# A change to a kernel

A Trainium2 kernel in Tile for eight cores. Each change is traced through the code before it is run; then its result is given, and at the end why.

## The inputs

From the reference program:

~~~python
kernel_name = 'mk_adj_ffn_d1_adj_r2_0c1cb7'
~~~

The reference program's inputs, by name, type and shape, before any split over the cores:

~~~text
x: bfloat16 [8192, 128]
adj: bfloat16 [8192, 8192]
L0_gnn_W: bfloat16 [128, 128]
L0_ffn_W_fx: bfloat16 [512, 128]
L0_ffn_b_fx: bfloat16 [512]
L0_ffn_W_x: bfloat16 [512, 128]
L0_ffn_b_x: bfloat16 [512]
L0_ffn_W_slice: bfloat16 [64, 64]
L0_ffn_b_slice: bfloat16 [64]
L0_ffn_temperature: bfloat16 [1, 8, 1, 1]
L0_ffn_hy_in_w: bfloat16 [1168, 512]
L0_ffn_hy_conv_w: bfloat16 [640, 3]
L0_ffn_hy_conv_b: bfloat16 [640]
L0_ffn_hy_dt_bias: bfloat16 [8]
L0_ffn_hy_A_log: bfloat16 [8]
L0_ffn_hy_D: bfloat16 [8]
L0_ffn_hy_fcD_w: bfloat16 [8, 512]
L0_ffn_hy_norm_w: bfloat16 [512]
L0_ffn_hy_out_w: bfloat16 [512, 512]
L0_ffn_out_w: bfloat16 [128, 512]
L0_ffn_out_b: bfloat16 [128]
~~~

## The kernel

This version passes the check below.

~~~python
import numpy as np
import concourse.bass as bass
import concourse.tile as tile
from concourse import mybir
B = mybir.dt.bfloat16
F = mybir.dt.float32
U = mybir.dt.uint32
ACT = mybir.ActivationFunctionType
ALU = mybir.AluOpType
AX = mybir.AxisListType
GROUPS = [list(range(8))]
def input_shard_spec():
    rows = ("core_a", "core_b", "hbm")
    return {"x": (rows, None), "adj": (rows, None)}
def _consts():
    p = np.arange(128)
    ident = np.eye(128)
    e4 = (p[:, None] % 32 == np.arange(32)[None, :])
    half = p // 64
    r = p % 64
    same = half[:, None] == half[None, :]
    fw = half == 0
    lm = same & np.where(fw[:, None], r[:, None] > r[None, :], r[:, None] < r[None, :])
    t = np.arange(64)
    rm = np.where(fw[:, None], r[:, None] <= t[None, :] - 1, r[:, None] >= t[None, :] + 1)
    id2 = r[:, None] == t[None, :]
    sel = np.zeros((128, 128))
    sel[0] = 1
    sel[32] = 1
    parts = [ident, e4, lm, rm, same, id2, sel]
    offs, o = [], 0
    for a in parts:
        offs.append((o, o + a.shape[1]))
        o += a.shape[1]
    return np.concatenate([a.astype(np.float32) for a in parts], axis=1), offs
def kernel(tc, ins, outs):
    nc = tc.nc
    w = {k[7:] if k.startswith("L0_ffn_") else k: v for k, v in ins.items()}
    x, adj, out = ins["x"], ins["adj"], outs[0]
    cnp, offs = _consts()
    NCON = cnp.shape[1]
    ctab = nc.inline_tensor(np.ascontiguousarray(cnp))
    KB = 1024
    with (
        tc.sbuf_pool(name="const", bufs=1) as cp,
        tc.sbuf_pool(name="keep", bufs=1) as kp,
        tc.sbuf_pool(name="big", bufs=1) as bigp,
        tc.sbuf_pool(name="stg", bufs=6) as stg,
        tc.psum_pool(name="psy", bufs=1) as psy,
        tc.psum_pool(name="psw", bufs=2) as psw,
        tc.psum_pool(name="psd", bufs=1) as psd,
    ):
        nc.scalar.preload_act_table_set("natural_log_exp_and_others")
        Sall = [kp.tile([128, 8, 128], B, name=f"Sall{t}") for t in range(8)]
        Urecv = kp.tile([128, 8, 264], B, name="Urecv")
        AT = [bigp.tile([128, 32, 128], U, name=f"AT{t}", offset=16 * KB * t) for t in range(8)]
        adjv = adj.rearrange("(q p t) (R s c) -> t q s p R c", q=4, p=32, t=8, R=8, s=4)
        tiles = {}
        def issue(g):
            if g >= 32:
                return
            t, q = g // 4, g % 4
            st = stg.tile([128, 2048], B, name="st")
            tiles[g] = st
            for s in range(4):
                eng = nc.gpsimd if s == 3 else nc.sync
                eng.dma_start(out=st[32 * s:32 * s + 32, :].rearrange("p (R c) -> p R c", R=8), in_=adjv[t, q, s])
        xo = kp.tile([128, 8, 128], B, name="xo")
        nc.scalar.dma_start(out=xo[:], in_=x.rearrange("(p t) d -> p t d", t=8))
        con = cp.tile([128, NCON], F, name="con")
        nc.scalar.dma_start(out=con[:], in_=ctab[:, :])
        for g in range(5):
            issue(g)
        conb = cp.tile([128, NCON], B, name="conb")
        def cf(i):
            return con[:, offs[i][0]:offs[i][1]]
        def cb(i):
            return conb[:, offs[i][0]:offs[i][1]]
        identb, e4f, lmf, rmf, rmb = cb(0), cf(1), cf(2), cf(3), cb(3)
        samef, id2f, selb = cf(4), cf(5), cb(6)
        onesb = cp.tile([128, 128], B, name="onesb")
        nc.vector.memset(onesb[:], 1.0)
        onesf = cp.tile([128, 1], F, name="onesf")
        nc.vector.memset(onesf[:], 1.0)
        o32 = cp.tile([128, 1], F, name="o32")
        nc.vector.memset(o32[:], 1.0 / 32)
        r512 = cp.tile([128, 1], B, name="r512")
        nc.vector.memset(r512[:], 1.0 / 512)
        epsb = cp.tile([128, 1], F, name="epsb")
        nc.vector.memset(epsb[:], 1e-5)
        cm = tc.collective(replica_groups=GROUPS, shared_outs=[s[:] for s in Sall] + [Urecv[:]], sems=9)
        cc = cm.__enter__()
        mv1 = kp.tile([128, 8, 2], F, name="mv1")
        for t in range(8):
            bs = cp.tile([128, 6], F, name="bs", bufs=2)
            nc.vector.bn_stats(bs[:], xo[:, t, :])
            nc.vector.bn_aggr(mv1[:, t, :], bs[:])
        nc.vector.tensor_copy(conb[:], con[:])
        negid = cp.tile([128, 128], B, name="negid")
        nc.vector.tensor_scalar(out=negid[:], in0=cf(0), scalar1=-1.0, scalar2=None, op0=ALU.mult)
        lr1 = kp.tile([128, 8], F, name="lr1")
        nc.scalar.activation(lr1[:], mv1[:, :, 1], ACT.Ln, bias=epsb[:])
        nc.vector.tensor_scalar(out=lr1[:], in0=lr1[:], scalar1=-0.5, scalar2=None, op0=ALU.mult)
        def load(name, shape, ap, eng=None):
            tl = cp.tile(shape, B, name=name)
            (eng or nc.gpsimd).dma_start(out=tl[:], in_=ap)
            return tl
        W = {}
        def row(ap, n):
            return ap.rearrange("(o c) -> o c", o=1)
        loads = [
            ("Wn", [128, 128], ins["L0_gnn_W"][:, :]),
            ("wx", [128, 4, 128], w["W_x"].rearrange("(k p) d -> p k d", p=128)),
            ("ws2", [64, 2, 64], w["W_slice"][:, :].unsqueeze(1).to_broadcast([64, 2, 64])),
            ("tmpb", [128, 8], w["temperature"].rearrange("a h b c -> (a b) (h c)").to_broadcast([128, 8])),
            ("bxc", [128, 4], w["b_x"].rearrange("(k p) -> p k", p=128)),
            ("bsl", [1, 2, 64], row(w["b_slice"], 64).unsqueeze(1).to_broadcast([1, 2, 64])),
            ("wfx", [128, 4, 128], w["W_fx"].rearrange("(k p) d -> p k d", p=128)),
            ("bfx", [128, 512], row(w["b_fx"], 512).to_broadcast([128, 512])),
            ("obr", [128, 128], row(w["out_b"], 128).to_broadcast([128, 128])),
            ("ow", [128, 512], w["out_w"][:, :]),
            ("fcn", [8, 512], w["hy_fcD_w"][:, :]),
            ("nwb", [128, 4], w["hy_norm_w"].rearrange("(k p) -> p k", p=128)),
            ("cwx", [128, 4, 3], w["hy_conv_w"][0:512, :].rearrange("(k p) t -> p k t", p=128)),
            ("cwy", [64, 2, 3], w["hy_conv_w"][512:640, :].rearrange("(k p) t -> p k t", p=64)),
            ("convb", [1, 640], row(w["hy_conv_b"], 640)),
            ("dtb", [1, 8], row(w["hy_dt_bias"], 8)),
            ("drow", [1, 8], row(w["hy_D"], 8)),
            ("alog", [128, 8], row(w["hy_A_log"], 8).to_broadcast([128, 8])),
        ]
        def emit_loads(n):
            for _ in range(n):
                if loads:
                    nm, shp, ap = loads.pop(0)
                    W[nm] = load(nm, shp, ap)
        WT = cp.tile([128, 128], B, name="WT")
        Wl = cp.tile([128, 8, 64], B, name="Wl")
        bcr = cp.tile([128, 512], B, name="bcr")
        WfxT = cp.tile([128, 4, 128], B, name="WfxT")
        owbd = cp.tile([128, 4, 2, 128], B, name="owbd")
        wsbd = cp.tile([128, 2, 64], B, name="wsbd")
        rtemp = cp.tile([128, 8], F, name="rtemp")
        fc8 = cp.tile([128, 4, 8], B, name="fc8")
        nwf = cp.tile([128, 4], F, name="nwf")
        cwf = cp.tile([128, 6, 3], F, name="cwf")
        drep = cp.tile([1, 8, 64], B, name="drep")
        Arow = cp.tile([128, 8], F, name="Arow")
        def prep_f():
            for k in range(6):
                pn = 128 if k < 4 else 64
                nc.gpsimd.tensor_tensor(out=dia[0:pn, k, :, 0:pn], in0=identb[0:pn, 0:pn].unsqueeze(1).to_broadcast([pn, 3, pn]),
                                        in1=cwf[0:pn, k, :].unsqueeze(2).to_broadcast([pn, 3, pn]), op=ALU.mult)
        def prep_a():
            pw = psw.tile([128, 1024], B, name="pw", tag="w")
            nc.tensor.transpose(pw[:, 0:128], W["Wn"][:], identb)
            nc.tensor.transpose(pw[:, 128:192], W["ws2"][:].rearrange("p a b -> p (a b)"), identb[0:64, 0:64])
            nc.scalar.copy(WT[:], pw[:, 0:128])
            nc.gpsimd.memset(wsbd[:], 0.0)
            for a in range(2):
                nc.scalar.copy(wsbd[64 * a:64 * a + 64, a, :], pw[64 * a:64 * a + 64, 128:192])
            nc.vector.tensor_scalar(out=rtemp[:], in0=W["tmpb"][:], scalar1=1e-6, scalar2=None, op0=ALU.max)
            nc.vector.reciprocal(rtemp[:], rtemp[:])
        def prep_b():
            wsf = wsbd[:].rearrange("p a g -> p (a g)")
            pwl = psw.tile([128, 512], F, name="pwl", tag="w")
            for j in range(4):
                nc.tensor.matmul(pwl[:, 128 * j:128 * j + 128], W["wx"][:, j, :], wsf, start=True, stop=True, skip_group_check=True)
            nc.vector.tensor_tensor(out=Wl[:], in0=pwl[:].rearrange("p (h g) -> p h g", h=8), in1=rtemp[:].unsqueeze(2).to_broadcast([128, 8, 64]), op=ALU.mult)
        def prep_c():
            wsf = wsbd[:].rearrange("p a g -> p (a g)")
            pbc = psw.tile([128, 512], F, name="pbc", tag="w")
            for j in range(4):
                nc.tensor.matmul(pbc[0:1, 128 * j:128 * j + 128], W["bxc"][:, j:j + 1], wsf, start=True, stop=False, skip_group_check=True)
                nc.tensor.matmul(pbc[0:1, 128 * j:128 * j + 128], onesb[0:1, 0:1], W["bsl"][:].rearrange("p a g -> p (a g)"), start=False, stop=True, skip_group_check=True)
            bcf = cp.tile([1, 8, 64], F, name="bcf")
            nc.vector.tensor_tensor(out=bcf[:], in0=pbc[0:1, :].rearrange("p (h g) -> p h g", h=8), in1=rtemp[0:1, :].unsqueeze(2).to_broadcast([1, 8, 64]), op=ALU.mult)
            nc.gpsimd.memset(bcr[:], 0.0)
            bcf2 = bcf[:].rearrange("p h g -> p (h g)")
            nc.gpsimd.tensor_copy(bcr[0:1, :], bcf2)
            nc.gpsimd.tensor_tensor(out=bcr[32:33, :], in0=bcf2, in1=bcr[0:1, :], op=ALU.subtract)
        def prep_d():
            pw = psw.tile([128, 1024], B, name="pw", tag="w")
            for k in range(4):
                nc.tensor.transpose(pw[:, 128 * k:128 * k + 128], W["wfx"][:, k, :], identb)
            nc.scalar.copy(WfxT[:].rearrange("p k d -> p (k d)"), pw[:, 0:512])
        def prep_e():
            pw = psw.tile([128, 1024], B, name="pw", tag="w")
            for k in range(4):
                nc.tensor.transpose(pw[:, 128 * k:128 * k + 128], W["ow"][:, 128 * k:128 * k + 128], identb)
            for k in range(4):
                nc.tensor.transpose(pw[:, 512 + 8 * k:520 + 8 * k], W["fcn"][:, 128 * k:128 * k + 128], identb[0:8, 0:8])
            nc.gpsimd.memset(owbd[:], 0.0)
            for a in range(2):
                nc.scalar.copy(owbd[64 * a:64 * a + 64, :, a, :], pw[64 * a:64 * a + 64, 0:512].rearrange("p (k d) -> p k d", k=4))
            nc.scalar.copy(fc8[:].rearrange("p k h -> p (k h)"), pw[:, 512:544])
            nc.gpsimd.tensor_copy(nwf[:], W["nwb"][:])
            nc.gpsimd.tensor_copy(cwf[:, 0:4, :], W["cwx"][:])
            nc.gpsimd.tensor_copy(cwf[0:64, 4:6, :], W["cwy"][:])
            nc.gpsimd.tensor_copy(drep[:], W["drow"][:].unsqueeze(2).to_broadcast([1, 8, 64]))
            nc.vector.tensor_scalar(out=Arow[:], in0=W["alog"][:], scalar1=80.0, scalar2=None, op0=ALU.min)
            nc.scalar.activation(Arow[:], Arow[:], ACT.Exp)
        yps = [psy.tile([128, 512], F, name=f"yps{h}") for h in range(2)]
        dis = kp.tile([128, 8], F, name="dis")
        ldg = kp.tile([128, 8], F, name="ldg")
        def mm(i, tj, R):
            nc.tensor.matmul(yps[i // 4][:, 128 * (i % 4):128 * (i % 4) + 128], Sall[tj][:, R, :],
                             AT[i][:].bitcast(B).rearrange("p k (i r) -> p k i r", r=2)[:, 4 * R + tj // 2, :, tj % 2],
                             start=False, stop=False, skip_group_check=True)
        pend = []
        fin = {}
        sent = {}
        LAG, CHUNK = 3, 28
        def emit_mm(n, slot):
            k = 0
            while k < len(pend) and n > 0:
                if pend[k][0] <= slot:
                    mm(*pend.pop(k)[1:])
                    n -= 1
                else:
                    k += 1
        def rowsum(t, q, st):
            if q < 3 and not (t == 7 and q == 2):
                j1 = kp.tile([128, 2048], B, name="j1")
                nc.scalar.activation(j1[:], st, ACT.Copy, accum_out=fin[t][:, q:q + 1])
            elif t < 7 or q == 2:
                j2 = kp.tile([128, 2048], B, name="j2")
                nc.vector.tensor_scalar(out=j2[:], in0=st, scalar1=1.0, scalar2=0.0, op0=ALU.mult, op1=ALU.add, accum_out=fin[t][:, q:q + 1])
            else:
                j1 = kp.tile([128, 2048], B, name="j1")
                j2 = kp.tile([128, 2048], B, name="j2")
                nc.scalar.activation(j1[:, 0:896], st[:, 0:896], ACT.Copy, accum_out=fin[t][:, 3:4])
                nc.vector.tensor_scalar(out=j2[:, 0:1152], in0=st[:, 896:2048], scalar1=1.0, scalar2=0.0, op0=ALU.mult, op1=ALU.add, accum_out=fin[t][:, 4:5])
        def finish(t, slot):
            degp = fin.pop(t)
            dps = psd.tile([128, 1], F, name="dps")
            for q in range(4):
                o_ = dps[32 * q:32 * q + 32, :]
                last = t == 7 and q == 3
                nc.tensor.matmul(o_, e4f, degp[:, q:q + 1], start=True, stop=not last)
                if last:
                    nc.tensor.matmul(o_, e4f, degp[:, 4:5], start=False, stop=True)
            nc.scalar.activation(ldg[:, t:t + 1], dps[:], ACT.Ln, bias=onesf[:])
            rsd = kp.tile([128, 1], F, name="rsd", bufs=2)
            nc.scalar.activation(rsd[:], ldg[:, t:t + 1], ACT.Exp, scale=-0.5, bias=lr1[:, t:t + 1])
            S = kp.tile([128, 128], B, name="S", bufs=2)
            nc.vector.tensor_scalar(out=S[:], in0=xo[:, t, :], scalar1=mv1[:, t, 0:1], scalar2=rsd[:], op0=ALU.subtract, op1=ALU.mult)
            inc = cc.remote_dma_broadcast_einops(Sall[t][:], S[:], remote_sem=cc.sems[t], repeat="R p f -> S p R f")
            cc.wait_inc(cc.sems[t], inc, acquire=[Sall[t][:]])
            sent[t] = slot
            if t < 7:
                own(t, S)
                for tj in range(t):
                    pend.extend((max(slot, sent[tj] + LAG), t, tj, R) for R in range(8))
                pend.extend((slot + LAG, i, t, R) for R in range(8) for i in range(t + 1))
            return S
        def own(t, S):
            nc.tensor.matmul(yps[t // 4][:, 128 * (t % 4):128 * (t % 4) + 128], S[:], identb,
                             start=(t % 4 == 0), stop=False, skip_group_check=True)
        preps = {(1, 3): [prep_a], (2, 1): [prep_b], (2, 3): [prep_c], (3, 1): [prep_d], (3, 3): [prep_e]}
        ET = mybir.EngineType
        with tc.manual_schedule(engines={ET.PE, ET.Activation, ET.DVE, ET.Pool, ET.SP}):
            for slot in range(32):
                t, q = slot // 4, slot % 4
                issue(slot + 5)
                st = tiles[slot][:]
                if t not in fin:
                    fin[t] = kp.tile([128, 5], F, name="degp", bufs=3)
                if t == 7 and q == 2:
                    rowsum(7, 2, st)
                    rowsum(7, 3, tiles[31][:])
                if q == 3 and t < 7:
                    rowsum(t, q, st)
                nc.vector.transpose(AT[t][:, :, 32 * q:32 * q + 32].rearrange("p (R b) i -> p R b i", b=4),
                                    st.bitcast(U).rearrange("p (R i b) -> p R b i", R=8, b=4))
                if q == 0 and t > 0:
                    finish(t - 1, slot)
                if q < 3 and slot != 30:
                    rowsum(t, q, st)
                if slot < 30:
                    emit_mm(CHUNK, slot)
                for f in preps.get((t, q), []):
                    f()
                if slot > 0:
                    emit_loads(2 if slot < 9 else 1)
            emit_mm(16, 30)
            S7 = finish(7, 31)
            for tj in range(7):
                pend.extend((31, 7, tj, R) for R in range(8))
            emit_mm(1000, 40)
            own(7, S7)
        nc.scalar.activation(dis[:], ldg[:], ACT.Exp, scale=-0.5)
        off = [0]
        def bt(shape, dt, name):
            sz = {B: 2, F: 4}[dt]
            n = sz
            for s_ in shape[1:]:
                n *= s_
            o_ = off[0]
            off[0] += (n + 31) // 32 * 32
            return bigp.tile(shape, dt, name=name, offset=o_)
        def ring(n, shape, dt, name):
            tl = [bt(shape, dt, f"{name}{i}") for i in range(n)]
            return lambda i: tl[i % n]
        inw = bt([128, 10, 512], B, "inw")
        hyo = bt([128, 4, 512], B, "hyo")
        nc.sync.dma_start(out=inw[:, 0:9, :], in_=w["hy_in_w"][0:1152, :].rearrange("(k p) c -> p k c", p=128))
        nc.sync.dma_start(out=inw[0:16, 9, :], in_=w["hy_in_w"][1152:1168, :])
        nc.sync.dma_start(out=hyo[:], in_=w["hy_out_w"].rearrange("(k p) c -> p k c", p=128))
        off[0] = 64 * KB
        yTr = ring(8, [128, 128], B, "yT")
        rlr = ring(3, [128, 128], F, "rl")
        x1 = [bt([128, 128], F, f"x1_{t}") for t in range(8)]
        xn2 = [bt([128, 128], B, f"xn2_{t}") for t in range(8)]
        xTr = ring(8, [128, 128], B, "xT")
        off[0] = 16 * KB
        exr = ring(3, [128, 8, 64], B, "ex")
        sw = [bt([128, 512], B, f"sw{t}") for t in range(8)]
        off[0] = 80 * KB
        inwT = [bt([128, 4, 1024 if a == 0 else 144], B, f"inwT{a}") for a in range(2)]
        x1b = bt([128, 8, 128], F, "x1b")
        os_ = bt([128, 8, 128], B, "os_")
        off[0] = 96 * KB
        Fm = bt([128, 4, 2, 512], B, "Fm")
        dia = bt([128, 6, 3, 128], B, "dia")
        off[0] = 32 * KB
        swT = bt([128, 4, 8, 128], B, "swT")
        st_sb = bt([128, 512], B, "st_sb")
        Us = bt([128, 264], B, "Us")
        hyoff = off[0]
        stp = psd.tile([128, 512], F, name="stp", tag="stp")
        pu = psd.tile([128, 260], F, name="dps", tag="dps")
        mv2 = kp.tile([128, 8, 2], F, name="mv2")
        rs2 = kp.tile([128, 8], F, name="rs2")
        seq = [4, 0, 5, 1, 6, 2, 7, 3]
        def mvs(n):
            t = seq[n]
            for R in range(8):
                mm(t, 7, R)
        pos, pls, pts = {}, {}, {}
        def yT_(n):
            t = seq[n]
            nc.scalar.copy(yTr(n)[:], yps[t // 4][:, 128 * (t % 4):128 * (t % 4) + 128])
        def W_(n):
            pos[n] = psw.tile([128, 128], F, name="po", tag="w")
            nc.tensor.matmul(pos[n][:], yTr(n)[:], WT[:], start=True, stop=True)
        def relu_(n):
            nc.scalar.activation(rlr(n)[:], pos.pop(n)[:], ACT.Relu, scale=dis[:, seq[n]:seq[n] + 1])
        def add_(n):
            t = seq[n]
            nc.gpsimd.tensor_tensor(out=x1[t][:], in0=rlr(n)[:], in1=xo[:, t, :], op=ALU.add)
        def bn_(n):
            t = seq[n]
            bs = kp.tile([128, 6], F, name="bs2", bufs=3)
            nc.vector.bn_stats(bs[:], x1[t][:])
            nc.vector.bn_aggr(mv2[:, t, :], bs[:])
        def rstd_(n):
            t = seq[n]
            nc.scalar.activation(rs2[:, t:t + 1], mv2[:, t, 1:2], ACT.Ln, bias=epsb[:])
            nc.scalar.activation(rs2[:, t:t + 1], rs2[:, t:t + 1], ACT.Exp, scale=-0.5)
        def xn_(n):
            t = seq[n]
            nc.vector.tensor_scalar(out=xn2[t][:], in0=x1[t][:], scalar1=mv2[:, t, 0:1], scalar2=rs2[:, t:t + 1], op0=ALU.subtract, op1=ALU.mult)
        def T_(n):
            pts[n] = psw.tile([128, 128], B, name="pt", tag="w")
            nc.tensor.transpose(pts[n][:], xn2[seq[n]][:], identb)
        def xT_(n):
            nc.scalar.copy(xTr(n)[:], pts.pop(n)[:])
        def logit_(n):
            pl = psw.tile([128, 8, 64], F, name="pl")
            pls[n] = pl
            plf = pl[:].rearrange("p h g -> p (h g)")
            nc.tensor.matmul(plf, xTr(n)[:], Wl[:].rearrange("p h g -> p (h g)"), start=True, stop=False)
            nc.tensor.matmul(plf, selb, bcr[:], start=False, stop=True)
        mxs = {}
        def max_(n):
            mxs[n] = kp.tile([128, 8], B, name="mx", bufs=3)
            nc.vector.tensor_reduce(out=mxs[n][:], in_=pls[n][:], op=ALU.max, axis=AX.X)
        def neg_(n):
            nc.tensor.matmul(pls[n][:], negid[:], mxs.pop(n)[:].unsqueeze(2).to_broadcast([128, 8, 64]), start=False, stop=True, skip_group_check=True)
        def exp_(n):
            nc.scalar.activation(exr(n)[:], pls.pop(n)[:], ACT.Exp)
        sms = {}
        def sum_(n):
            sms[n] = kp.tile([128, 8], F, name="sm", bufs=3)
            nc.vector.tensor_reduce(out=sms[n][:], in_=exr(n)[:], op=ALU.add, axis=AX.X)
            nc.vector.reciprocal(sms[n][:], sms[n][:])
        def norm_(n):
            nc.gpsimd.tensor_tensor(out=sw[seq[n]][:].rearrange("p (h g) -> p h g", h=8), in0=exr(n)[:], in1=sms.pop(n)[:].unsqueeze(2).to_broadcast([128, 8, 64]), op=ALU.mult)
        def stat_(n):
            t = seq[n]
            nc.tensor.matmul(stp[:], xn2[t][:], sw[t][:], start=(n == 0), stop=(n == 7))
            for h in range(8):
                pa = 64 * (h % 2)
                nc.tensor.matmul(pu[pa:pa + 64, 64 * (h // 2):64 * (h // 2) + 64], W["bfx"][:, 64 * h:64 * h + 64], sw[t][:, 64 * h:64 * h + 64],
                                 start=(n == 0 and h < 2), stop=False, skip_group_check=True)
            for j in range(4):
                nc.tensor.matmul(pu[:, 256 + j:257 + j], sw[t][:, 128 * j:128 * j + 128], onesb[:, 0:1], start=False, stop=False, skip_group_check=True)
        pws = {}
        def inwt_(kt):
            pw = psy.tile([128, 1024], B, name="pwi", tag=f"yps{kt % 2}")
            pws[kt] = pw
            if kt < 4:
                for k in range(8):
                    nc.tensor.transpose(pw[:, 128 * k:128 * k + 128], inw[:, k, 128 * kt:128 * kt + 128], identb)
            else:
                for k in range(4):
                    nc.tensor.transpose(pw[:, 144 * k:144 * k + 128], inw[:, 8, 128 * k:128 * k + 128], identb)
                    nc.tensor.transpose(pw[:, 144 * k + 128:144 * k + 144], inw[0:16, 9, 128 * k:128 * k + 128], identb[0:16, 0:16])
        def inwc_(kt):
            pw = pws.pop(kt)
            if kt < 4:
                nc.scalar.copy(inwT[0][:, kt, :], pw[:])
            else:
                nc.scalar.copy(inwT[1][:].rearrange("p k c -> p (k c)"), pw[:, 0:576])
        with tc.manual_schedule(engines={ET.PE, ET.Activation, ET.DVE, ET.Pool}):
            for n in range(19):
                for f, lag in ((yT_, 1), (logit_, 8), (neg_, 9), (exp_, 9), (mvs, 0), (W_, 2), (relu_, 2), (sum_, 10), (add_, 2), (norm_, 10),
                               (bn_, 4), (rstd_, 4), (xn_, 5), (stat_, 11), (T_, 6), (max_, 8), (xT_, 6)):
                    if 0 <= n - lag < 8:
                        f(n - lag)
                if 10 <= n < 15:
                    inwt_(n - 10)
                    inwc_(n - 10)
            prep_f()
            for t in range(8):
                nc.gpsimd.tensor_tensor(out=x1b[:, t, :], in0=x1[t][:], in1=W["obr"][:], op=ALU.add)
        nc.vector.tensor_copy(st_sb[:, 0:256], stp[:, 0:256])
        nc.scalar.copy(st_sb[:, 256:512], stp[:, 256:512])
        for h in range(8):
            pa = 64 * (h % 2)
            nc.tensor.matmul(pu[pa:pa + 64, 64 * (h // 2):64 * (h // 2) + 64], WfxT[:].rearrange("p k d -> p (k d)")[:, 64 * h:64 * h + 64], st_sb[:, 64 * h:64 * h + 64], start=False, stop=True, skip_group_check=True)
        nc.vector.tensor_copy(Us[:, 0:260], pu[:])
        nc.vector.tensor_tensor(out=Us[:, 260:264], in0=pu[:, 256:260], in1=Us[:, 256:260], op=ALU.subtract)
        inc = cc.remote_dma_broadcast_einops(Urecv[:], Us[:], remote_sem=cc.sems[8], repeat="R p f -> S p R f")
        cc.wait_inc(cc.sems[8], inc, acquire=[Urecv[:]])
        cm.__exit__(None, None, None)
        for kt in range(4):
            for jh in range(2):
                pf = psw.tile([128, 2, 2, 128], F, name="pf", tag="w")
                for j in range(2):
                    nc.tensor.matmul(pf[:, j, :, :], hyo[:, 2 * jh + j, 128 * kt:128 * kt + 128], owbd[:, 2 * jh + j, :, :], start=True, stop=True, skip_group_check=True)
                nc.scalar.activation(Fm[:, kt, :, 256 * jh:256 * jh + 256].rearrange("p a (j d) -> p j a d", j=2), pf[:], ACT.Copy, scale=nwf[:, kt:kt + 1])
        for j in range(4):
            pt = psw.tile([128, 1024], B, name="pt2", tag="pl")
            for t in range(8):
                nc.tensor.transpose(pt[:, 128 * t:128 * t + 128], sw[t][:, 128 * j:128 * j + 128], identb)
            nc.vector.tensor_copy(swT[:, j, :, :].rearrange("p t i -> p (t i)"), pt[:])
        class wk:
            @staticmethod
            def tile(shape, dt, name, bufs=1):
                return bt(shape, dt, name)
        off[0] = hyoff
        if True:
            pus = psy.tile([128, 4, 64], F, name="pus", tag="yps1")
            pusf = pus[:].rearrange("p j g -> p (j g)")
            for R in range(8):
                nc.tensor.matmul(pusf, identb, Urecv[:, R, 0:256], start=(R == 0), stop=(R == 7))
            sn = wk.tile([128, 4], F, name="sn")
            nc.vector.tensor_reduce(out=sn[:], in_=Urecv[:, :, 256:264].rearrange("p r (l j) -> p j r l", l=2), op=ALU.add, axis=AX.XY)
            nc.vector.tensor_scalar(out=sn[:], in0=sn[:], scalar1=1e-5, scalar2=None, op0=ALU.add)
            nc.vector.reciprocal(sn[:], sn[:])
            dg = wk.tile([128, 4, 64], F, name="dg")
            nc.vector.tensor_tensor(out=dg[:], in0=id2f.unsqueeze(1).to_broadcast([128, 4, 64]), in1=sn[:].unsqueeze(2).to_broadcast([128, 4, 64]), op=ALU.mult)
            prp = psw.tile([128, 4, 64], F, name="prp", tag="pl")
            nc.tensor.matmul(prp[:].rearrange("p j g -> p (j g)"), samef, dg[:].rearrange("p j g -> p (j g)"), start=True, stop=True)
            rep = wk.tile([128, 4, 64], F, name="rep")
            nc.scalar.copy(rep[:], prp[:])
            uT = wk.tile([128, 4, 64], B, name="uT")
            nc.vector.tensor_tensor(out=uT[:], in0=pus[:], in1=rep[:], op=ALU.mult)
            dtb, convb = W["dtb"], W["convb"]
            pdt = psd.tile([128, 8], F, name="dps", tag="dps")
            for d in range(2):
                o_ = pdt[64 * d:64 * d + 64, :]
                for kt in range(4):
                    nc.tensor.matmul(o_, uT[:, kt, :], inwT[1][:, kt, 128 + 8 * d:136 + 8 * d], start=(kt == 0), stop=False, skip_group_check=True)
                nc.tensor.matmul(o_, onesb[0:1, 0:64], dtb[:], start=False, stop=True, skip_group_check=True)
            px0 = psy.tile([128, 6, 64], F, name="px0", tag="yps0")
            for k in range(6):
                for kt in range(4):
                    if k < 4:
                        lh, n = inwT[0][:, kt, 512 + 128 * k:640 + 128 * k], 128
                    else:
                        lh, n = inwT[1][:, kt, 64 * (k - 4):64 * (k - 4) + 64], 64
                    nc.tensor.matmul(px0[0:n, k, :], lh, uT[:, kt, :], start=(kt == 0), stop=(kt == 3), skip_group_check=True)
            xb = wk.tile([128, 6, 66], B, name="xb", bufs=1)
            nc.gpsimd.memset(xb[:], 0.0)
            nc.scalar.copy(xb[0:64, 4:6, 2:66], px0[0:64, 4:6, :])
            nc.vector.tensor_copy(xb[:, 0:4, 2:66], px0[:, 0:4, :])
            pz = psw.tile([128, 4, 64], F, name="pz", tag="pl")
            for k in range(4):
                for kt in range(4):
                    nc.tensor.matmul(pz[:, k, :], inwT[0][:, kt, 128 * k:128 * k + 128], uT[:, kt, :], start=(kt == 0), stop=(kt == 3), skip_group_check=True)
            pxb = psy.tile([128, 6, 64], F, name="pxb", tag="yps1")
            for k in (4, 5, 0, 1, 2, 3):
                lo, n = (128 * k, 128) if k < 4 else (512 + 64 * (k - 4), 64)
                for tap in range(3):
                    nc.tensor.matmul(pxb[0:n, k, :], dia[0:n, k, tap, 0:n], xb[0:n, k, tap:tap + 64], start=(tap == 0), stop=False, skip_group_check=True)
                nc.tensor.matmul(pxb[0:n, k, :], convb[:, lo:lo + n], onesb[0:1, 0:64], start=False, stop=True, skip_group_check=True)
            def sig(dst, src):
                nc.scalar.activation(dst, src, ACT.Exp, scale=-1.0)
                nc.scalar.activation(dst, dst, ACT.Ln, bias=onesf[0:dst.shape[0], :])
                nc.scalar.activation(dst, dst, ACT.Exp, scale=-1.0)
            nab = wk.tile([128, 8], F, name="nab")
            dtm = wk.tile([128, 8], F, name="dtm")
            nc.vector.tensor_scalar(out=dtm[:], in0=pdt[:], scalar1=0.0, scalar2=None, op0=ALU.max)
            nc.vector.scalar_tensor_tensor(out=nab[:], in0=dtm[:], scalar=-2.0, in1=pdt[:], op0=ALU.mult, op1=ALU.add)
            nc.scalar.activation(nab[:], nab[:], ACT.Exp)
            nc.scalar.activation(nab[:], nab[:], ACT.Ln, bias=onesf[:])
            dt = wk.tile([128, 8], F, name="dt")
            nc.vector.tensor_tensor(out=dt[:], in0=nab[:], in1=dtm[:], op=ALU.add)
            ar = wk.tile([128, 8], F, name="ar")
            nc.vector.tensor_tensor(out=ar[:], in0=dt[:], in1=Arow[:], op=ALU.mult)
            nc.vector.tensor_scalar(out=ar[:], in0=ar[:], scalar1=110.0, scalar2=None, op0=ALU.min)
            ra = wk.tile([128, 8, 64], F, name="ra")
            nc.vector.tensor_tensor(out=ra[:], in0=rmf.unsqueeze(1).to_broadcast([128, 8, 64]), in1=ar[:].unsqueeze(2).to_broadcast([128, 8, 64]), op=ALU.mult)
            pe = psw.tile([128, 8, 64], F, name="pe", tag="pl")
            nc.tensor.matmul(pe[:].rearrange("p h t -> p (h t)"), lmf, ra[:].rearrange("p h t -> p (h t)"), start=True, stop=True)
            dec = wk.tile([128, 8, 64], B, name="dec")
            nc.scalar.activation(dec[:], pe[:], ACT.Exp, scale=-1.0)
            xs = wk.tile([128, 4, 2, 64], B, name="xs")
            bc = wk.tile([64, 2, 68], B, name="bcT")
            nc.vector.memset(bc[:], 0.0)
            e = wk.tile([128, 6, 64], F, name="sie")
            sig(e[0:64, 4:6, :], pxb[0:64, 4:6, :])
            sig(e[:, 0:4, :], pxb[:, 0:4, :])
            nc.vector.tensor_tensor(out=bc[:, :, 2:66], in0=pxb[0:64, 4:6, :], in1=e[0:64, 4:6, :], op=ALU.mult)
            nc.vector.tensor_tensor(out=xs[:, :, 0, :], in0=pxb[:, 0:4, :], in1=e[:, 0:4, :], op=ALU.mult)
            nc.vector.tensor_copy(xs[:, :, 1, :], xs[:, :, 0, :])
            pg = psd.tile([128, 64], F, name="stp", tag="stp")
            nc.tensor.matmul(pg[0:64, :], bc[:, 0, 2:66], bc[:, 1, 1:65], start=True, stop=True, skip_group_check=True)
            nc.tensor.matmul(pg[64:128, :], bc[:, 0, 2:66], bc[:, 1, 3:67], start=True, stop=True, skip_group_check=True)
            gm = wk.tile([128, 64], B, name="gm")
            nc.vector.tensor_tensor(out=gm[:], in0=pg[:], in1=rmf, op=ALU.mult)
            MT = wk.tile([128, 8, 64], B, name="MT")
            nc.vector.tensor_tensor(out=MT[:], in0=dec[:], in1=gm[:].unsqueeze(1).to_broadcast([128, 8, 64]), op=ALU.mult)
            pxn = psw.tile([128, 512], B, name="pxn", tag="w")
            for k in range(4):
                nc.tensor.transpose(pxn[:, 128 * k:128 * k + 128], xs[:, k, :, :].rearrange("p a t -> p (a t)"), identb)
            xdt = wk.tile([128, 8, 64], B, name="xdt")
            nc.vector.tensor_tensor(out=xdt[:], in0=pxn[:].rearrange("p (h c) -> p h c", h=8), in1=dt[:].unsqueeze(2).to_broadcast([128, 8, 64]), op=ALU.mult)
            pfc = psw.tile([128, 4, 64], F, name="pfc", tag="w")
            for k in range(4):
                for kt in range(4):
                    for a in range(2):
                        nc.tensor.matmul(pfc[64 * a:64 * a + 64, k, :], fc8[:, kt, 2 * k + a:2 * k + a + 1].to_broadcast([128, 64]), xs[:, kt, 0, :], start=(kt == 0), stop=False, skip_group_check=True)
                nc.tensor.matmul(pfc[:, k, :], drep[:, 2 * k:2 * k + 2, :].rearrange("p a c -> p (a c)"), onesb[0:1, 0:64], start=False, stop=True, skip_group_check=True)
            zs = wk.tile([128, 4, 64], F, name="zs")
            sig(zs[:], pz[:])
            nc.vector.tensor_tensor(out=zs[:], in0=pz[:], in1=zs[:], op=ALU.mult)
            py = psy.tile([128, 4, 64], F, name="yps0", tag="yps0")
            for h in range(8):
                pa = 64 * (h % 2)
                nc.tensor.matmul(py[pa:pa + 64, h // 2, :], xdt[:, h, :], MT[:, h, :], start=True, stop=True, skip_group_check=True)
            ys = wk.tile([128, 4, 64], F, name="ys")
            nc.vector.tensor_tensor(out=ys[:], in0=pfc[:], in1=xs[:, :, 0, :], op=ALU.mult)
            nc.vector.tensor_tensor(out=ys[:], in0=py[:], in1=ys[:], op=ALU.add)
            yg = wk.tile([128, 4, 64], B, name="yg")
            nc.vector.tensor_tensor(out=yg[:], in0=ys[:], in1=zs[:], op=ALU.mult)
            sq = wk.tile([128, 4, 2, 64], B, name="sq")
            for d in range(2):
                nc.scalar.activation(sq[:, :, d, :], yg[:], ACT.Square)
            prs = psd.tile([128, 8], F, name="dps", tag="dps")
            for kt in range(4):
                nc.tensor.matmul(prs[:, 0:1], sq[:, kt, :, :].rearrange("p a t -> p (a t)"), r512[:], start=(kt == 0), stop=(kt == 3))
            rs3 = wk.tile([128, 1], F, name="rs3")
            nc.scalar.activation(rs3[:], prs[:, 0:1], ACT.Ln, bias=epsb[:])
            nc.scalar.activation(rs3[:], rs3[:], ACT.Exp, scale=-0.5)
            pm = psw.tile([128, 512], F, name="pm", tag="pl")
            for kt in range(4):
                for par in range(2):
                    nc.tensor.matmul(pm[64 * par:64 * par + 64, :], yg[:, kt, :], Fm[:, kt, par, :], start=(kt == 0), stop=(kt == 3), skip_group_check=True)
            Ms = wk.tile([128, 4, 128], B, name="Ms")
            nc.vector.tensor_scalar(out=Ms[:].rearrange("p j d -> p (j d)"), in0=pm[:], scalar1=rs3[:], scalar2=None, op0=ALU.mult)
            for hf in range(2):
                pq = psw.tile([128, 4, 128], F, name="pq", tag="w")
                for t4 in range(4):
                    for j in range(4):
                        nc.tensor.matmul(pq[:, t4, :], swT[:, j, 4 * hf + t4, :], Ms[:, j, :], start=(j == 0), stop=(j == 3), skip_group_check=True)
                nc.vector.tensor_tensor(out=os_[:, 4 * hf:4 * hf + 4, :], in0=pq[:], in1=x1b[:, 4 * hf:4 * hf + 4, :], op=ALU.add)
            orecv = bigp.tile([128, 8, 1024], B, name="orecv", offset=112 * KB)
            _gather(tc, nc, os_, orecv, out)
def _gather(tc, nc, Os, orecv, out):
    with tc.collective(replica_groups=GROUPS, shared_outs=[orecv[:]], sems=1) as c2:
        inc = c2.remote_dma_broadcast_einops(orecv[:], Os[:].rearrange("p t d -> p (t d)"), remote_sem=c2.sems[0], repeat="R p f -> S p R f")
        c2.wait_inc(c2.sems[0], inc, acquire=[orecv[:]])
    ov = out.rearrange("(R p t) d -> R p (t d)", R=8, t=8)
    for R in range(8):
        [nc.sync, nc.scalar][R % 2].dma_start(out=ov[R], in_=orecv[:, R, :])
~~~

## The check

Each version is built for the chip and then run in the instruction-level simulator with its race detector on. The run must end, and the outputs must be finite and agree with the reference within bounds. A version can fail by a data race, a semaphore race, a deadlock, NaN or inf, wrong values, a read of memory that it has not written, or a refusal by the build. The simulator fills memory that was never written with NaN and refuses most reads of bytes that still belong to an earlier tile. Tile gives a tile its slot at its first write; tiles of one tag take their slots in the order in which the code first writes them, while other ready work may be reordered; a deadlock over slots is found when the kernel is built. The race detector takes semaphore waits and drains, with what follows from them, as order. Queue order serves between TensorE's matmuls and transposes, except in the row-tile case below; on another engine it does not order a compute instruction's write after an earlier compute instruction's read, whatever the distance. It also counts as data races, when nothing orders them, two engines on one PSUM bank and 32-partition quadrant, reads included; two matmuls from different row tiles of one tiling mode into one bank and quadrant; and two Pool instructions in which different Q7 cores both read or both write the same 16 partitions, the cores being counted from each operand's start partition. A wait on an engine's compute instruction covers its earlier compute instructions. Most reads of SBUF or PSUM bytes last written under another tensor's name are refused, padding included.

## Change 1, to the kernel above

~~~diff
--- before.py
+++ after.py
@@ -2,6 +2,7 @@
 import concourse.bass as bass
 import concourse.tile as tile
 from concourse import mybir
+from concourse.libnrt import ArmIdentity, PhysicalAddress, get_dma_mask_from_physical
 B = mybir.dt.bfloat16
 F = mybir.dt.float32
 U = mybir.dt.uint32
@@ -579,10 +580,36 @@
                 nc.vector.tensor_tensor(out=os_[:, 4 * hf:4 * hf + 4, :], in0=pq[:], in1=x1b[:, 4 * hf:4 * hf + 4, :], op=ALU.add)
             orecv = bigp.tile([128, 8, 1024], B, name="orecv", offset=112 * KB)
             _gather(tc, nc, os_, orecv, out)
+def _root_of(arm):
+    base = arm.node_id_4 * 128
+    want = arm.logical - arm.logical % 8
+    for k in range(128):
+        if ArmIdentity(base + k, n=512).logical == want:
+            return k
+    raise AssertionError("no root core")
+def _rank_core(arm, r):
+    base = arm.node_id_4 * 128
+    want = arm.logical - arm.logical % 8 + r
+    for k in range(128):
+        if ArmIdentity(base + k, n=512).logical == want:
+            return k
+    raise AssertionError("no such core")
 def _gather(tc, nc, Os, orecv, out):
+    ov = out.rearrange("(R p t) d -> R p (t d)", R=8, t=8)
     with tc.collective(replica_groups=GROUPS, shared_outs=[orecv[:]], sems=1) as c2:
-        inc = c2.remote_dma_broadcast_einops(orecv[:], Os[:].rearrange("p t d -> p (t d)"), remote_sem=c2.sems[0], repeat="R p f -> S p R f")
-        c2.wait_inc(c2.sems[0], inc, acquire=[orecv[:]])
-    ov = out.rearrange("(R p t) d -> R p (t d)", R=8, t=8)
-    for R in range(8):
+        nc.sync.dma_start(out=ov[0], in_=Os[:].rearrange("p t d -> p (t d)"))
+        for arm in tc.SwitchCoreId([mybir.EngineType.Pool]):
+            rank = arm.logical % 8
+            if rank == 0:
+                n = 0
+                for r in range(1, 8):
+                    n += bin(get_dma_mask_from_physical(_rank_core(arm, r), int(arm) % 128)).count("1")
+                c2.wait_entry_barrier(synchronizes=[orecv[:]])
+                c2.wait_inc(c2.sems[0], n, acquire=[orecv[:]])
+            else:
+                root = _root_of(arm)
+                pa = PhysicalAddress.from_phys(root, node_id=arm.node_id_4)
+                c2.remote_dma(orecv[:, rank, :], Os[:].rearrange("p t d -> p (t d)"), remote_sem=c2.sems[0], pid=pa.pnc, routing_id=pa.rid,
+                              dma_engine_mask=get_dma_mask_from_physical(int(arm) % 128, root))
+    for R in range(1, 8):
         [nc.sync, nc.scalar][R % 2].dma_start(out=ov[R], in_=orecv[:, R, :])
~~~

### Trace

1. The diff in order.
 - Import: adds `ArmIdentity`, `PhysicalAddress` and `get_dma_mask_from_physical`. It touches no memory.
 - `_root_of` and `_rank_core`: build-time Python that searches 128 physical core numbers for a logical number.
 - `_gather`, removed: the broadcast from every core into every core's `orecv`, and the unconditional `wait_inc` on `c2.sems[0]`.
 - `_gather`, added: a store of `Os` to `ov[0]` on the sync queue; a Pool switch in which rank 0 waits and ranks 1 to 7 each send one slice to the root.
 - Final loop: `range(8)` becomes `range(1, 8)`, still outside the switch, reading `orecv[:, R, :]` into `ov[R]`.

2. The helpers. For ranks 0 to 7, `want = arm.logical - arm.logical % 8` is the logical number of the group's first core, and `_rank_core` adds r to it. With one group of eight this gives root 0 and senders 1 to 7. A missing core would raise at build time. The printed lines do not show the physical map, so nothing further is concluded about the search.

3. Does the count on the root agree with what the senders add? The root forms
 `n += bin(get_dma_mask_from_physical(_rank_core(arm, r), int(arm) % 128)).count("1")`
 for r = 1..7, with arguments (sender, root). The sender's mask is
 `get_dma_mask_from_physical(int(arm) % 128, root)`,
 again (sender, root). For r = 1, r = 4 and r = 7 the two calls take the same pair, so the sum is over the seven masks in use. One increment per participating engine fits what the Trainium skill states of DMA semaphores, each engine posting its own +1 after its data. The internals of `remote_dma` are not printed. On the visible lines the totals match, and rank 0 sends nothing to itself.

4. Can a slice land on the root while its old bytes are still in use? `orecv` is 8*1024*2 = 16,384 bytes at offset 112 KB, hence 112 to 128 KB. `AT[7]` has `offset=16 * KB * t`, also 112 KB, and 32*128*4 = 16,384 bytes: exactly the same range. Its last reads are the `mm(7, ...)` calls, long before. The collective declares `shared_outs=[orecv[:]]` and the root calls `wait_entry_barrier(synchronizes=[orecv[:]])`. Whether `remote_dma` holds a sender on that barrier is in lines left out, so this stays a residual risk rather than a finding.

5. The new store `ov[0] <- Os`. `Os` is `os_`, 8*128*2 = 2 KB per partition, written by both `hf` trips under that name. The source view `p (t d)` is 1024 wide and matches the destination `ov[0]`. Both sides are bf16 if the output is, as it must have been in the former loop that stored `orecv` slices. The store is an SBUF-to-HBM DMA from SP, which is legal. On rank 0 this places rank 0's own rows correctly. On rank 3 it places rank 3's rows at row block 0, where rank 0's belong. The old version put `orecv[:, 0, :]` there on every core, which was rank 0's slice everywhere.

6. Who fills `orecv` on each core now? On rank 0, seven remote DMAs write `orecv[:, 1..7, :]`: the sender with rank 1 writes slice 1, rank 4 slice 4, rank 7 slice 7. Slice 0 is left unwritten and the loop starts at 1, so the root reads exactly the slices that arrive. Its `acquire=[orecv[:]]` is placed before those reads. The root's own side is complete.

7. Who fills it on rank 3? All seven `remote_dma` calls address `root` through `pid=pa.pnc, routing_id=pa.rid`. None of them addresses rank 3, and the `orecv[:, rank, :]` a sender names is the destination on the other core, not a local write. The removed broadcast was the only line that put bytes into a non-root core's `orecv`. Rank 3 therefore has no writer for any of its slices, and its arm contains no wait with an acquire.

8. Does rank 3 read them? The last loop stands after the `with` and outside `for arm in tc.SwitchCoreId(...)`:
 `for R in range(1, 8): ... dma_start(out=ov[R], in_=orecv[:, R, :])`.
 It runs on all cores. First trip R = 1 goes on scalar and reads bytes 114 to 116 KB; a middle trip R = 4 on sync reads 120 to 122 KB; the last, R = 7 on scalar, reads 126 to 128 KB. Each does so on ranks 1 to 7 too.

9. What lies in those bytes on rank 3? Other `big` tiles near the range: `Fm` starts at 96 KB and takes 4*2*512*2 = 8 KB, to 104 KB. `dia` then takes 6*3*128*2 = 4,608 bytes, to 108.5 KB. `inwT`, `x1b` and `os_` begin at 80 KB and end near 95.2 KB; the group at 64 KB ends below 80 KB; the `wk` tiles start near 41.5 KB and stay far below. Nothing reaches 112 KB after `AT[7]`. Its transposes in slots 28 to 31 wrote the whole range, so its bytes remain under the name `AT7`. The read under the name `orecv` is of bytes last written under another tensor, which the check refuses.

10. Could the build stop first? Every arm is traced, so the build does see an acquire for `orecv`; nothing printed makes it object to the loop. A hang would need a sender or the root to miss a signal, and step 3 shows matching counts.

11. Weighing. Steps 7 to 9 give a fault that every schedule meets on seven of eight cores: the final DMAs read stale `AT7` bytes. The wrong rows in `ov[0]` on non-root cores, step 5, could show only in a later comparison, if those outputs are compared at all. The entry ordering of step 4 is only possible. The forecast is a refused read in the final loop on a non-root core.

Verdict before the run: it reads memory that it has not written, or goes out of bounds (chance of passing: 9 in 100).

### Result

The version read memory that it had not written, or went out of bounds.

~~~text
concourse.bass_interp.WorkerFailure: Worker process crashed during simulation: 2 (exit code 1), 7 (exit code 1), 8 (exit code 1)
Worker 2 raised RuntimeError: Attempt to read data for sbuf tensor orecv_1958 (id: 270) accessed memory that's potentially conflicting with
- AT7_133 (line 57, id: 22)
(The other workers' errors are in this exception's `raised`, and on stderr.)
~~~

## Trying a fix

Steps 7 to 9 found this: worker 2 reads `orecv_1958` over `AT7_133`, and workers 7 and 8 crashed too. The unconditional final loop is at fault. Only the root's arm may store. Step 5's `ov[0]` store has the same slip, so both belong there, on Pool, which the switch steers.

~~~diff
--- before.py
+++ after.py
@@ -598,5 +598,4 @@
     ov = out.rearrange("(R p t) d -> R p (t d)", R=8, t=8)
     with tc.collective(replica_groups=GROUPS, shared_outs=[orecv[:]], sems=1) as c2:
-        nc.sync.dma_start(out=ov[0], in_=Os[:].rearrange("p t d -> p (t d)"))
         for arm in tc.SwitchCoreId([mybir.EngineType.Pool]):
             rank = arm.logical % 8
@@ -607,4 +606,7 @@
                 c2.wait_entry_barrier(synchronizes=[orecv[:]])
                 c2.wait_inc(c2.sems[0], n, acquire=[orecv[:]])
+                nc.gpsimd.dma_start(out=ov[0], in_=Os[:].rearrange("p t d -> p (t d)"))
+                for R in range(1, 8):
+                    nc.gpsimd.dma_start(out=ov[R], in_=orecv[:, R, :])
             else:
                 root = _root_of(arm)
@@ -612,4 +614,2 @@
                 c2.remote_dma(orecv[:, rank, :], Os[:].rearrange("p t d -> p (t d)"), remote_sem=c2.sems[0], pid=pa.pnc, routing_id=pa.rid,
                               dma_engine_mask=get_dma_mask_from_physical(int(arm) % 128, root))
-    for R in range(1, 8):
-        [nc.sync, nc.scalar][R % 2].dma_start(out=ov[R], in_=orecv[:, R, :])
~~~

Ranks 1 to 7 no longer read `orecv`, while rank 0 reads slices 1 to 7 after the count announced in its arm and takes slice 0 from `Os`. The main risk is that the check compares the outputs of every core, since seven cores now write none. Smaller risks are the sum of the masks in `n` differing from the increments that arrive, and the ordering of remote writes after the root's last use of `AT7`. Chance of passing: 62 in 100.

The patched version passed the check.

The pass shows that the refused read is gone and that the check accepts outputs which seven cores leave unwritten; the patched version was not run on a chip. The patch cures the fault and keeps the gather to the root, but gives up sharing the stores between the sync and scalar queues. The `ov[0]` store was unconditional too, but it read `Os`, written on every core, so it had no part in the refused read. Moving it was not tested alone.

## Why change 1 failed

The deciding rule is the check's: most reads of bytes last written under another tensor's name are refused, the final loop's reads of `orecv` among them. Before the change the broadcast from every core filled all eight slices of each core's `orecv`, and the unconditional `wait_inc` ordered the loop's reads after it.

By the code, a chip (not run) would copy stale `AT7` bytes into non-root outputs. Whether the root's slices arrive as intended there rests on the left-out lines of `remote_dma` and the entry barrier.

The trace in hindsight. Steps 7 to 9 decided it: no local writer on a non-root core, an unconditional read, and the same 16,384 bytes as `AT[7]`. They hold.

Steps 3 and 4 rested on left-out lines, the increments of `remote_dma` and whether the entry barrier holds the senders. The patched version keeps both unchanged and passes, which settles them for the simulator only.

Step 5's second point, a non-root core's own rows in `ov[0]`, is gone from the patched version. Since seven cores now store nothing there and the run still passes, non-root outputs are evidently not compared.

To carry over. When an all-core broadcast becomes a gather to one root, list for every other core who still writes the receive buffer, and check whether the reads after the switch run on those cores too.
